# A change to a kernel

A Trainium2 kernel in raw Bass. Each change is traced through the code before it is run; then its result is given, and at the end why.

## The inputs

From the reference program:

~~~python
kernel_name = 'mk_gnn_ffn_d1_gnn_r16_ef57d3'
~~~

The reference program's inputs, by name, type and shape:

~~~text
x: float32 [3125, 256]
src: int32 [53125]
dst: int32 [53125]
edge_type_8: int32 [53125]
L0_gnn_weight: float32 [8, 256, 256]
L0_gnn_bias: float32 [256]
L0_ffn_gate_w: float32 [256, 16]
L0_ffn_gate_b: float32 [16]
L0_ffn_w1: float32 [16, 256, 512]
L0_ffn_w2: float32 [16, 256, 512]
L0_ffn_w3: float32 [16, 512, 256]
~~~

## The kernel

This version passes the check below. Parts that the changes do not touch are left out, as marked.

~~~python
from contextlib import ExitStack
import concourse.bass as bass
from concourse import mybir
F32 = mybir.dt.float32
F32R = mybir.dt.float32r
F16 = mybir.dt.float16
I32 = mybir.dt.int32
ALU = mybir.AluOpType
ACT = mybir.ActivationFunctionType
AX = mybir.AxisListType
P = 128
NODES, DIM, RELS = 3125, 256, 8
EDGES = 53125
EXPERTS, HIDDEN = 16, 512
EPS = 1e-5
KT = DIM // P
HT = HIDDEN // P
TP = 125
TILES = NODES // TP
XN = 6
LOAD = 5
X_LOADS = TILES // LOAD
SPREAD = ((0, 112), (112, TP))
CE = 125
CHUNKS = EDGES // CE
TC = CHUNKS // TILES
GROUPS = ((0, 3), (3, 6), (6, 9), (9, 12), (12, 15), (15, 17))
NG = len(GROUPS)
HALF = NG // 2
GC = 3
EQ, EJ = 85, CHUNKS // 85
HOT = NG
HOT_AHEAD = 3
WIN = 32
KEYS = WIN * RELS
SPAN = 280
MAX_OFF = SPAN - WIN
TK = TP * RELS
BK = SPAN * RELS
GEN_W = 5
GEN_N = TP // GEN_W
SCALE = 2.0 ** 11
LOWEST = -3.0e38
NEVER = -30000.0
RO = RELS * DIM
QW = 512
PAIRS = 2 * NODES
SLOT_TILES = (PAIRS + EXPERTS * P) // P
SLOTS = SLOT_TILES * P
AHEAD = 3
OCT = 8
HALF_OCT = OCT // 2
OCTS = -(-(SLOT_TILES + AHEAD) // OCT)
XS_TILES = OCTS * OCT
ZT = 7
W12 = 2 * KT * HIDDEN
W3 = HT * DIM
YR = 2 * (W12 + W3) // DIM
LAST_PAIRS = 2
FIRST_PART = 21
HOT_TILES = 18
MID_TOKEN = TILES // 2 * TP
E_STEP = 32
# ... lines 64 to 66 left out
def build(nc, x, src, dst, etype, w_rel, b_rel, gate_w, gate_b, w1, w2, w3, out):
    x_tab = nc.dram_tensor("x_tab", (NODES, 2 * DIM), F16, kind="Internal").ap()
    x2_tab = nc.dram_tensor("x2_tab", (NODES, DIM), F32, kind="Internal").ap()
    xs_tab = nc.dram_tensor("xs_tab", (XS_TILES * P, DIM), F32, kind="Internal").ap()
    y_tab = nc.dram_tensor("y_tab", (SLOTS, DIM), F32, kind="Internal").ap()
    with ExitStack() as ctx:
        def sb(name, shape, dt=F32):
            return ctx.enter_context(nc.sbuf_tensor(name, shape, dt))
        def sem(name):
            return ctx.enter_context(nc.semaphore(name))
        ident = sb("ident", [P, P])
        ones = sb("ones", [P, P])
        before = sb("before", [P, P], F16)
# ... lines 80 to 119 left out
        TG = [1, TILES, NG]
# ... lines 121 to 140 left out
        TE = [TP, TILES, EXPERTS]
        ET = [TP, EXPERTS, TILES]
# ... lines 143 to 156 left out
        EE = [TP, EXPERTS, EXPERTS]
# ... lines 158 to 177 left out
        t_rank = sb("t_rank", [1, EXPERTS])
# ... lines 179 to 190 left out
        xsT = operands[:, 0:2 * DIM].rearrange("p (h k n) -> p h k n", h=2, k=KT)
        hidT = operands[:, 2 * DIM:2 * DIM + 2 * HIDDEN].rearrange("p (h k n) -> p h k n", h=2, k=HT)
        hot_room = hot[0:TP, :, :, :].rearrange("p g c k -> p (g c k)")
        got_room = got[0:TP, :, :].rearrange("p c d -> p (c d)")
        got_hots = 2 * (TILES - HOT_TILES) * P
        slot_hot = got_room[:, got_hots:got_hots + 2 * TILES * SLOT_TILES].rearrange("p (n h) -> p n h", h=SLOT_TILES)
        token = sb("token", [P, XS_TILES], I32)
        first_idx = sb("first_idx", [P, 2], I32)
        oct_idx = sb("oct_idx", [P, OCT], I32)
        oct_f = sb("oct_f", [1, EXPERTS])
        oct_r = sb("oct_r", [1, EXPERTS], I32)
        oct_end = sb("oct_end", [1, EXPERTS], I32)
        xg = x_sb[:, 0:OCT, :]
        low_hi = sb("low_hi", [TP, 2, TILES])
# ... lines 205 to 209 left out
        half_f = sb("half_f", [1, 1])
        pairs_i = sb("pairs_i", [1, 1], I32)
        early_i = sb("early_i", [1, 1], I32)
# ... lines 213 to 218 left out
        xs = ffn[:, 2 * HIDDEN + DIM:2 * HIDDEN + 3 * DIM].rearrange("p (s d) -> p s d", s=2)
        ps = ctx.enter_context(nc.psum_tensor("ps", [P, 8, QW], F32))
# ... lines 221 to 291 left out
        token_done = sem("token_done")
        oct_ready = sem("oct_ready")
        oct_got = [sem(f"oct_got{n}") for n in range(2)]
        xs_stored = sem("xs_stored")
        raw_in = [sem(f"raw_in{k}") for k in range(2)]
        first_high = sem("first_high")
        silu_loaded = sem("silu_loaded")
        split_high = sem("split_high")
        split12 = sem("split12")
        split3 = sem("split3")
        slot_free = sem("slot_free")
        xs_first = [sem(f"xs_first{n}") for n in range(2)]
        xs_in = [sem(f"xs_in{n}") for n in range(2)]
        xs_turned = sem("xs_turned")
        xsT_high = sem("xsT_high")
        xsT_ready = sem("xsT_ready")
        up1_done = sem("up1_done")
        up2_done = sem("up2_done")
# ... lines 310 to 323 left out
        WIN_BANK, MSG_BANK, T_BANK, GATE_BANK = (0, 1, 2, 5, 6, 7), 3, 4, 4
        UP_BANK, XS_BANK, HID_BANK, Y_BANK = 0, 2, 3, 4
        SUM_BANK = (5, 6, 7, 0, 1, 2)
        CHOICE_STEPS = 6
        SWEEP_STEPS = 2 * CHOICE_STEPS + 7
        RANK_BANK, LATE_BANK, CODE_BANK, INV_BANK = 0, 2, 6, 5
        tab_stores = -(-SLOT_TILES // ZT)
        def bc(ap, shape, axis):
            return ap.unsqueeze(axis).to_broadcast(shape)
        def buffer(i, n0, n1):
            return sums[:, bass.ds(i % 2, 1), :, :, n0:n1].rearrange("p a k r n -> p (a k r) n")
        def low_hot(k, t):
            n = (t if t < HOT_TILES else t - HOT_TILES) * 2 + k
            return (hot_room if t < HOT_TILES else got_room)[:, n * P:(n + 1) * P]
        rank_at = ps[0:TP, RANK_BANK, 0:FIRST_PART * EXPERTS].rearrange("p (t e) -> p t e", e=EXPERTS)
        late_at = ps[0:TP, LATE_BANK, 0:(TILES + 1 - FIRST_PART) * EXPERTS].rearrange("p (t e) -> p t e", e=EXPERTS)
        def node_tile(i, b, single):
            return nc.s_assert_within(i * single + b, 0, TILES - 1,
                                      skip_runtime_bounds_check_because="single is zero in general sweeps, b in a single one")
        @block.sync
        def _(sp):
            for n in range(X_LOADS):
                if n == 2:
                    for hbm, rows in ((dst, e_dst), (etype, e_typ), (src, e_src)):
                        sp.dma_start(rows, hbm.rearrange("(q e) -> q e", q=EQ)).then_inc(edges_in, 16)
                t0, t1 = n * LOAD, (n + 1) * LOAD
                rows = x[t0 * TP:t1 * TP, :].rearrange("(t p) d -> p t d", p=TP)
                for p0, p1 in SPREAD:
                    sp.dma_start(acc[p0:p1, t0:t1, :], rows[p0:p1, :, :]).then_inc(batch_moved[n], 16)
            sp.dma_start(bias[:, :], b_rel.rearrange("(a d) -> a d", a=1).to_broadcast([P, DIM])).then_inc(small_in, 16)
            sp.dma_start(gw_sb[:, :, :], gate_w.rearrange("(k p) e -> p k e", p=P)).then_inc(small_in, 16)
            sp.dma_start(gb_sb[:, :], gate_b.rearrange("(a d) -> a d", a=1).to_broadcast([P, EXPERTS])).then_inc(small_in, 16)
            sp.dma_start(w_raw, w_rel.rearrange("r (a p) i -> p (r a) i", p=P)).then_inc(w_in, 16)
            for n in range(X_LOADS):
# ... lines 358 to 360 left out
                for p0, p1 in SPREAD:
                    sp.dma_start(rows[p0:p1, :, :], got[p0:p1, c0:c0 + LOAD, :]).then_inc(batch_moved[n], 16)
            sp.wait_ge(zeros_set, 1)
            for n in range(tab_stores):
# ... lines 365 to 368 left out
            def load_expert(i, k, e):
                for hbm, at, n in ((w1, 0, KT), (w2, W12 // 2, KT), (w3, W12, HT)):
                    cols = W3 if hbm is w3 else W12 // 2
                    place = raw[:, k, at:at + cols].rearrange("p (k n) -> p k n", k=n)
                    sp.dma_start(place, hbm[bass.ds(e, 1), :, :].rearrange("a (k p) n -> p (a k) n", p=P)).then_inc(raw_in[k], 16)
            sp.wait_ge(counts_ready, 5)
            visits = sp.value_load(n_visits[0:1, 0:1], min_val=TILES, max_val=TILES * TILES * GEN_W)
            most = TILES * TILES * GEN_W
            before = sp.snap(visits // most * (most - TILES), min_val=0, max_val=most - TILES)
            for n in range(X_LOADS):
# ... lines 379 to 382 left out
                for p0, p1 in SPREAD:
                    sp.dma_start(rows[p0:p1, :, :], x_sb[p0:p1, t0:t1, :]).then_inc(x2_stored, 16)
            sp.wait_ge(tail_clear, visits + 1)
            sp.sem_inc(tiles_begun, 1)
# ... lines 387 to 390 left out
            def store_oct(q):
                for n in range(2):
                    sp.wait_ge(oct_got[n], (q + 1) * HALF_OCT * 16)
                    sp.sem_inc(tiles_begun, 1)
                    sp.dma_start(xs_tab[bass.ds((q * 2 + n) * HALF_OCT * P, HALF_OCT * P), :].rearrange("(t p) d -> p t d", p=P),
                                 xg[:, n * HALF_OCT:(n + 1) * HALF_OCT, :]).then_inc(xs_stored, 16)
                    sp.wait_ge(xs_stored, (q * 2 + n + 2) * 16)
                    sp.sem_inc(tiles_begun, 1)
            sp.sem_inc(xs_stored, 16)
# ... lines 400 to 419 left out
        def _(pool):
            nc.gpsimd.memset(ident[:, :], 0.0).then_inc(pool_const, 1)
            nc.gpsimd.memset(ones[:, :], 1.0).then_inc(pool_const, 1)
            nc.gpsimd.memset(ones_h[:, :], 1.0).then_inc(pool_const, 1)
            pool.wait_ge(pool_const, 3)
            nc.gpsimd.affine_select(out=ident[:, :], in_=ident[:, :], compare_op=ALU.not_equal, fill=1.0, base=0,
                                    pattern=[[-1, P]], channel_multiplier=1).then_inc(const_ready, 1)
            nc.gpsimd.affine_select(out=before[:, :], in_=ones_h[:, :], compare_op=ALU.is_gt, fill=0.0, base=0,
                                    pattern=[[1, P]], channel_multiplier=-1).then_inc(const_ready, 1)
            nc.gpsimd.iota(iota_i[:, :], pattern=[[1, KEYS]], base=0, channel_multiplier=0).then_inc(iota_ready, 1)
            nc.gpsimd.iota(tile_i[:, :, :], pattern=[[1, TILES], [0, NG]], base=0, channel_multiplier=0).then_inc(iota_ready, 1)
            nc.gpsimd.iota(token_i[:, 0:2 * TILES], pattern=[[0, 2], [1, TILES]], base=-(TILES // 2), channel_multiplier=0).then_inc(iota_ready, 1)
            nc.gpsimd.iota(token_i[:, 2 * TILES:], pattern=[[0, 1]], base=0, channel_multiplier=1).then_inc(iota_ready, 1)
            nc.gpsimd.memset(ffn[:, :], 0.0).then_inc(zeros_set, 1)
            nc.gpsimd.memset(logit[:, :, :], 0.0).then_inc(acc_init, 1)
            def gather_turn(n):
                for g, (c0, c1) in enumerate(GROUPS):
                    pool.wait_ge(idx_ready, n * NG + g + 1)
                    pool.sem_inc(gathers_begun, 1)
                    for c in range(c0, c1):
                        nc.gpsimd.indirect_dma_start(
                            got[:, c, :], None, x_tab,
                            bass.IndirectOffsetOnAxis(ap=idx[:, c:c + 1], axis=0)).then_inc(gathered[c], 16)
            for n in range(X_LOADS):
                pool.wait_ge(batch_moved[n], 4 * 16)
# ... lines 445 to 449 left out
            def split_expert(i, k, used):
                e = i * 2 + k
                pool.wait_ge(raw_in[k], (i + 1) * 48)
                for n, (at, cols, free, from_one, done) in enumerate(((0, W12, up2_done, 0, split12), (W12, W3, y_done, 1, split3))):
# ... lines 454 to 458 left out
                    high = part[:, 2 * k, at:at + cols]
                    nc.gpsimd.tensor_scalar(high, whole, 1.0, 0.0, ALU.mult, ALU.add).then_inc(split_high, 1)
                    pool.wait_ge(split_high, (e - 2) * 2 + n + 1)
                    nc.gpsimd.tensor_tensor(part[:, 2 * k + 1, at:at + cols], whole, high.bitcast(F32),
                                            ALU.subtract).then_inc(done, 1)
            def gather_oct(q):
                pool.wait_ge(xs_stored, (q * 2 + 1) * 16)
                pool.sem_inc(slot_free, 1)
                nc.gpsimd.tensor_copy(oct_idx[:, :], token[:, bass.ds(q * OCT, OCT)]).then_inc(oct_ready, 1)
                pool.wait_ge(oct_ready, q + 1)
                pool.sem_inc(slot_free, 1)
                for u in range(OCT):
                    nc.gpsimd.indirect_dma_start(
                        xg[:, u, :], None, x2_tab,
                        bass.IndirectOffsetOnAxis(ap=oct_idx[:, u:u + 1], axis=0)).then_inc(oct_got[u // HALF_OCT], 16)
            pool.wait_ge(token_done, 2)
            pool.wait_ge(tabs_zeroed, tab_stores * 16)
            pool.wait_ge(x2_stored, 2 * X_LOADS * 16)
            for u in range(2):
                nc.gpsimd.indirect_dma_start(
                    xs[:, u, :], None, x2_tab,
                    bass.IndirectOffsetOnAxis(ap=first_idx[:, u:u + 1], axis=0)).then_inc(xs_first[u], 16)
            gather_oct(0)
            pool.wait_ge(owner_done, 4)
            with pool.Fori(1, EXPERTS // 2) as i:
                for k in range(2):
                    begin = pool.value_load(oct_end[0:1, bass.ds(i * 2 + k - 1, 1)], min_val=1, max_val=OCTS)
# ... lines 486 to 492 left out
            last_oct = pool.value_load(oct_end[0:1, EXPERTS - 1:EXPERTS], min_val=1, max_val=OCTS)
            pool.wait_ge(xs_stored, (last_oct * 2 + 1) * 16)
            pool.sem_inc(slot_free, 1)
            def wait_stored(k, t):
                stored = pool.value_load(need[0:1, k, t:t + 1], min_val=16, max_val=(SLOT_TILES + 1) * 16)
                pool.wait_ge(y_stored, stored)
                pool.sem_inc(slot_free, 1)
            for t in range(TILES):
                if t % LOAD == 0:
                    wait_stored(0, t + LOAD - 1)
                nc.gpsimd.indirect_dma_start(
                    y1[:, t, :], None, y_tab,
                    bass.IndirectOffsetOnAxis(ap=pos2[:, 0, t:t + 1], axis=0)).then_inc(y_got[t], 16)
            pool.wait_ge(split12, EXPERTS)
            pool.wait_ge(split3, EXPERTS)
            for t in range(TILES):
# ... lines 509 to 515 left out
                nc.gpsimd.indirect_dma_start(
                    y2[:, t % YR, :], None, y_tab,
                    bass.IndirectOffsetOnAxis(ap=pos2[:, 1, t:t + 1], axis=0)).then_inc(y_got[t], 16)
        @block.scalar
        def _(act):
            for free in (moved_on, tail_clear, x2_kept):
                act.sem_inc(free, 1)
            act.sem_inc(y_stored, 16)
            act.wait_ge(zero_set, 1)
            def spread_x(n):
                t0, t1 = n * LOAD, (n + 1) * LOAD
                act.wait_ge(stats_done, t1)
                nc.scalar.activation(dev[0:TP, t0:t1], mv[0:TP, t0:t1, 1], ACT.Sqrt, bias=eps[0:TP, 1:2], scale=SCALE ** -2).then_inc(dev_done, 1)
            spread_x(0)
            for t in range(TILES):
# ... lines 531 to 546 left out
            def clear_sums(v):
                act.wait_ge(tile_summed, v + 1)
                act.sem_inc(tiles_begun, 1)
                nc.scalar.copy(room[:, 0:KT * BK], zero[:, 0:1].to_broadcast([P, KT * BK])).then_inc(sums_clear, 1)
            def clear_tail(i):
                nc.scalar.copy(buffer(i, SPAN - TP, SPAN), zero[:, 0:1].unsqueeze(1).to_broadcast([P, KT * RELS, TP])).then_inc(tail_clear, 1)
            def spread(v):
                act.wait_ge(stats2_done, v + 1)
                nc.scalar.activation(dev2[0:TP, :], mv2[0:TP, 1:2], ACT.Sqrt, bias=eps[0:TP, 0:1]).then_inc(dev2_done, 1)
            def keep_x2(v, i, b):
                tile = node_tile(i, b, single)
                act.wait_ge(xn2_ready, v + 1)
                nc.scalar.copy(x_sb[0:TP, bass.ds(tile, 1), :].rearrange("p a d -> p (a d)"), xn2[0:TP, :]).then_inc(x2_kept, 1)
                act.wait_ge(x2_turned, v + 2)
                act.wait_ge(gate_done, v + 1)
                nc.scalar.copy(x2T[:, :, :], ps[:, T_BANK, 0:KT * TP].rearrange("p (k n) -> p k n", k=KT)).then_inc(x2T_ready, 1)
            def move_on(v, i, groups):
                act.wait_ge(win_added, groups + NG)
                act.sem_inc(tiles_begun, 1)
                act.wait_ge(tile_summed, v + 1)
                act.sem_inc(tiles_begun, 1)
                nc.scalar.copy(buffer(i + 1, 0, SPAN - TP), buffer(i, TP, SPAN)).then_inc(moved_on, 1)
            def clear_old(v, i):
                act.wait_ge(moved_on, v + 2)
                clear_tail(i)
# ... lines 572 to 604 left out
            def first_weights(k):
                act.wait_ge(raw_in[k], 48)
                nc.scalar.copy(part[:, 2 * k, :], raw[:, k, :]).then_inc(first_high, 1)
            first_weights(0)
            nc.scalar.activation(dev2[0:TP, :], mv2[0:TP, 1:2], ACT.Silu).then_inc(silu_loaded, 1)
            def load_xs(j, s):
                act.wait_ge(xs_stored, (j // HALF_OCT + 2) * 16)
                act.dma_start(xs[:, s, :], xs_tab[bass.ds(j * P, P), :]).then_inc(xs_in[s], 16)
            def high_xs(j, s):
                act.wait_ge(xs_turned, j + 1)
                nc.scalar.copy(xsT[:, 0, :, :], ps[:, XS_BANK, 0:DIM].rearrange("p (k n) -> p k n", k=KT)).then_inc(xsT_high, 1)
                load_xs(j + 2, s)
            def high_hid(j):
                act.wait_ge(hid_turned, j + 1)
                nc.scalar.copy(hidT[:, 0, :, :], ps[:, HID_BANK, :].rearrange("p (k n) -> p k n", k=HT)).then_inc(hidT_high, 1)
            def expert_tile(i, u, first=False):
                j = i * 2 + u
                if not first:
                    act.wait_ge(y_done, j)
                    high_hid(j - 1)
                act.wait_ge(up1_done, j + 1)
                act.wait_ge(hid_ready, j)
                nc.scalar.activation(gate, ps[:, UP_BANK, :], ACT.Silu).then_inc(gate_ready, 1)
                act.wait_ge(up2_done, j + 1)
                high_xs(j + 1, 1 - u)
                if not first:
                    store_y(j - 1)
            def store_y(j):
                act.wait_ge(y_ready, j + 2)
                act.dma_start(y_tab[bass.ds(j * P, P), :], y_sb).then_inc(y_stored, 16)
            act.wait_ge(owner_done, 3)
            act.sem_inc(tiles_begun, 1)
            final_j = act.value_load(final[0:1, 0:1], min_val=0, max_val=SLOT_TILES - 1)
            pairs = act.value_load(pairs_i[0:1, 0:1], min_val=EXPERTS // 2, max_val=SLOT_TILES // 2)
            high_xs(0, 0)
            first_weights(1)
            act.wait_ge(pos_done, 1)
            expert_tile(0, 0, first=True)
            expert_tile(0, 1)
            with act.Fori(1, pairs) as i:
                for u in range(2):
                    expert_tile(i, u)
            act.wait_ge(y_done, final_j + 1)
            high_hid(final_j)
            store_y(final_j)
            act.wait_ge(xs_in[0], (pairs + 1) * 16)
            act.wait_ge(xs_in[1], pairs * 16)
            act.sem_inc(tiles_begun, 1)
            banks = len(SUM_BANK)
            def keep_sum(t):
                act.wait_ge(part_done, t + 1)
                if t >= banks:
                    act.wait_ge(out_ready, t - banks + 1)
                nc.scalar.copy(ps[0:TP, SUM_BANK[t % banks], 0:DIM], acc[:, t, :]).then_inc(first_sum, 1)
# ... lines 659 to 661 left out
            for t in range(TILES):
# ... lines 663 to 665 left out
                act.dma_start(out[t * TP + p0:t * TP + p1, :], acc[p0:p1, t, :]).then_inc(out_stored, 16)
            act.wait_ge(y_stored, (pairs * 2 + 1) * 16)
            act.sem_inc(tiles_begun, 1)
        @block.vector
        def _(dve):
            steps = [0]
            def step(ins):
                steps[0] += 1
                ins.then_inc(vec_step, 1)
                dve.wait_ge(vec_step, steps[0])
# ... lines 676 to 695 left out
            def statistics(n):
                t0, t1 = n * LOAD, (n + 1) * LOAD
                dve.wait_ge(batch_moved[n], 2 * 16)
                for t in range(t0, t1):
                    v.bn_stats(stat[0:TP, t, :], acc[:, t, :]).then_inc(stats_raw, 1)
                for t in range(t0, t1):
                    dve.wait_ge(stats_raw, t + 1)
                    v.bn_aggr(mv[0:TP, t, :], stat[0:TP, t, :]).then_inc(stats_done, 1)
            def scales(n):
                t0, t1 = n * LOAD, (n + 1) * LOAD
                dve.wait_ge(dev_done, n + 1)
                v.reciprocal(rstd[0:TP, t0:t1], dev[0:TP, t0:t1]).then_inc(rstd_raw, 1)
                dve.wait_ge(rstd_raw, n + 1)
                v.scalar_tensor_tensor(out=shift_n[0:TP, t0:t1], in0=mv[0:TP, t0:t1, 0], scalar=-1.0, in1=rstd[0:TP, t0:t1],
                                       op0=ALU.mult, op1=ALU.mult).then_inc(rstd_done, 1)
            def low_row(t):
                dve.wait_ge(xn_ready, t + 1)
                dve.wait_ge(row_high, t + 1)
                row = got[0:TP, t % (3 * LOAD), :]
                v.tensor_tensor(row[:, DIM:], xn[0:TP, t % XN, :], row[:, 0:DIM], ALU.subtract).then_inc(row_low, 1)
            def edge_keys():
                dve.wait_ge(edges_in, 3 * 16)
                step(v.tensor_copy(dst_f, e_dst))
                v.scalar_tensor_tensor(out=key_f, in0=dst_f, scalar=float(RELS), in1=e_typ, op0=ALU.mult, op1=ALU.add)
                v.tensor_copy(src_f, e_src)
                by_chunk = dst_f.rearrange("p (j e) -> p j e", j=EJ)
                v.tensor_reduce(ends[:, 0, :], by_chunk, AX.X, ALU.min)
                v.tensor_reduce(ends[:, 1, :], by_chunk, AX.X, ALU.max).then_inc(edge_rows, 1)
            statistics(0)
            scales(0)
# ... lines 726 to 787 left out
            def one_hots(turn, g):
                for c in range(*GROUPS[g]):
                    v.tensor_scalar(hot[0:CE, g % HOT, c - GROUPS[g][0], :], key_row[0:CE, :], pass0[0:CE, 0:1],
                                    drel[0:CE, bass.ds(turn * TC + c, 1)], ALU.add, ALU.is_equal).then_inc(hot_ready, 1)
            def offsets(turn, half):
                return dve.value_load(packed_i[0:1, bass.ds(turn * 2 + half, 1)], min_val=0, max_val=2 ** 24 - 1)
            second_reg = dve.alloc_register("second_half")
            def add_window(v0, turn, g, w, i, offs):
                n = (v0 + turn) * NG + g
                c0, c1 = GROUPS[g]
                off = ((offs >> (8 * (g % HALF))) & 255) + w * GEN_N
                off = nc.s_assert_within(off, 0, MAX_OFF,
                                         skip_runtime_bounds_check_because="offs is zero in general sweeps, w in a single one")
                dve.wait_ge(group_done, n + 1)
                dve.wait_ge(win_added, n + NG)
                window = sums[:, bass.ds(i % 2, 1), :, :, bass.ds(off, WIN)].rearrange("p a k r n -> p (a k r) n")
                v.tensor_tensor(window, window, ps[:, WIN_BANK[g], :].rearrange("p (q n) -> p q n", n=WIN), ALU.add).then_inc(win_added, 1)
                v.tensor_copy(idx[0:CE, c0:c1], gidx[0:CE, bass.ds((turn + 1) * TC + c0, c1 - c0)]).then_inc(idx_ready, 1)
            def buffer_moved(visit_now):
                dve.wait_ge(moved_on, visit_now + 1)
                dve.wait_ge(tail_clear, visit_now + 1)
            def tile_at(table, tile):
                return table[0:TP, bass.ds(tile, 1), :].rearrange("p a d -> p (a d)")
            def add_tile(n, tile, bank=MSG_BANK):
                dve.wait_ge(tile_summed, n + 2)
                v.scalar_tensor_tensor(out=tile_at(acc, tile), in0=ps[0:TP, bank, 0:DIM], scalar=1.0 / SCALE, in1=tile_at(acc, tile),
                                       op0=ALU.mult, op1=ALU.add).then_inc(acc_added, 1)
                dve.wait_ge(acc_added, n + 2)
                dve.sem_inc(stats2_begun, 1)
                v.bn_stats(stat2[0:TP, :], tile_at(acc, tile)).then_inc(stats2_raw, 1)
                dve.wait_ge(stats2_raw, n + 1)
                dve.sem_inc(stats2_begun, 1)
                v.bn_aggr(mv2[0:TP, :], stat2[0:TP, :]).then_inc(stats2_done, 1)
            def normalize2(n, tile):
                dve.wait_ge(dev2_done, n + 1)
                v.reciprocal(rstd2[0:TP, :], dev2[0:TP, :]).then_inc(rstd2_done, 1)
                dve.wait_ge(rstd2_done, n + 1)
                dve.wait_ge(x2_kept, n + 1)
                dve.wait_ge(x2_turned, n + 1)
                v.tensor_scalar(xn2[0:TP, :], tile_at(acc, tile), mv2[0:TP, 0:1], rstd2[0:TP, 0:1],
                                ALU.subtract, ALU.mult).then_inc(xn2_ready, 1)
            def add_gate_bias(n, tile):
                dve.wait_ge(gate_done, n + 2)
                v.tensor_tensor(tile_at(logit, tile), ps[0:TP, GATE_BANK, 0:EXPERTS], gb_sb[0:TP, :], ALU.add).then_inc(logit_done, 1)
            def in_sweep(sweep):
                count = [0]
                def then(ins):
                    count[0] += 1
                    ins.then_inc(choice_step, 1)
                    dve.wait_ge(choice_step, sweep * SWEEP_STEPS + count[0])
                    dve.sem_inc(stats2_begun, 1)
                return then
# ... lines 840 to 866 left out
            def low_hots(t0, t1):
                for t in range(t0, t1):
                    for k in range(2):
                        last = v.tensor_scalar(low_hot(k, t), lane_row[0:TP, :], low_f[:, k, t:t + 1], value[:, t:t + 1],
                                               ALU.is_equal, ALU.mult)
                return last
            def add_bias(n):
                rows = acc[:, n * LOAD:(n + 1) * LOAD, :]
                v.scalar_tensor_tensor(out=rows, in0=bc(bias_ps, [TP, LOAD, DIM], 1), scalar=first_pass[0:TP, 0:1],
                                       in1=rows, op0=ALU.mult, op1=ALU.add).then_inc(bias_added, 1)
            def turn(v0, i, b, w, parts=True, norm=True, last=False, then=None):
                groups = [(i, g) for g in range(HALF, NG)] + ([] if last else [(i + 1, g) for g in range(HALF)])
                coming = groups[HOT_AHEAD:]
# ... lines 880 to 922 left out
            with dve.Fori(0, tiles_n) as b:
                with dve.Fori(0, wins_n) as w:
# ... lines 925 to 955 left out
                    v.memset(first_pass[:, :], 0.0)
                    v.tensor_scalar(pass0[:, :], pass0[:, :], float(GEN_N * RELS), None, ALU.add).then_inc(pass_ready, 1)
                    dve.wait_ge(pass_ready, b * GEN_W + w + 1)
            dve.wait_ge(logit_done, visits + 1)
# ... lines 960 to 985 left out
            step(v.tensor_reduce(code_at[:, :], e_code[:, :], AX.X, ALU.add))
            v.tensor_scalar(code_diag[:, :], ident[0:TP, 0:SLOT_TILES], code_at[:, 0:1], None, ALU.mult).then_inc(own_summed, 1)
            lanes(FIRST_PART, TILES, step)
            low_hots(16, 18)
            dve.wait_ge(code_spread, 1)
            step(v.tensor_copy(code_row[:, :], ps[0:TP, CODE_BANK, 0:SLOT_TILES]))
            PAIR = [TP, TILES, SLOT_TILES]
            for k in range(2):
                v.tensor_tensor(slot_hot[:, k * TILES:(k + 1) * TILES, :], bc(code[:, k, :], PAIR, 2),
                                bc(code_row[:, :], PAIR, 1), ALU.is_equal).then_inc(inv_hots, 1)
            low_hots(18, TILES).then_inc(inv_hots, 1)
            dve.wait_ge(x2_stored, 2 * X_LOADS * 16)
            dve.wait_ge(inv_summed, 1)
            v.tensor_scalar(first_idx[:, :], ps[:, INV_BANK, 0:2], float(MID_TOKEN), None, ALU.add).then_inc(token_done, 1)
            v.tensor_scalar(token[:, 0:SLOT_TILES], ps[:, INV_BANK, 0:SLOT_TILES], float(MID_TOKEN), None, ALU.add).then_inc(token_done, 1)
            dve.wait_ge(own_turned, 1)
            v.tensor_scalar(owner[:, 0:SLOT_TILES], ps[0:1, UP_BANK + 1, 0:SLOT_TILES], -1.0, None, ALU.add).then_inc(owner_done, 1)
            step(v.tensor_reduce(half_f[:, :], t_incl[0:1, :], AX.X, ALU.max))
            step(v.tensor_scalar(end_i[:, :], half_f[:, :], 1.0, None, ALU.add))
            step(v.tensor_scalar(pairs_i[:, :], end_i[:, :], 1, None, ALU.logical_shift_right))
            step(v.tensor_copy(half_f[:, :], pairs_i[:, :]))
            v.tensor_scalar(early_i[:, :], half_f[:, :], float(-LAST_PAIRS), None, ALU.add)
            v.memset(owner[:, SLOT_TILES:], 0).then_inc(owner_done, 1)
            v.tensor_scalar(final[:, :], half_f[:, :], 2.0, -1.0, ALU.mult, ALU.add).then_inc(owner_done, 1)
            def split_first(k, which):
                dve.wait_ge(first_high, k + 1)
                for at, cols, done in which:
                    v.tensor_tensor(part[:, 2 * k + 1, at:at + cols], raw[:, k, at:at + cols],
                                    part[:, 2 * k, at:at + cols].bitcast(F32), ALU.subtract).then_inc(done, 1)
            UP_PARTS, DOWN_PART = (0, W12, split12), (W12, W3, split3)
            split_first(0, (UP_PARTS,))
            dve.wait_ge(owner_done, 3)
            def positions():
                for hot_k in (hot1, hot2):
                    step(v.tensor_tensor(hot_k, hot_k, bc(t_off[:, :], TE, 1), ALU.mult))
                for k, hot_k in enumerate((hot1, hot2)):
                    step(v.tensor_reduce(pos_f[:, k, :], hot_k, AX.X, ALU.add))
                step(v.tensor_tensor(pos_f[:, :, :], pos_f[:, :, :], high_i[:, :, :], ALU.add))
                v.scalar_tensor_tensor(out=pos_f[:, :, :], in0=pos_f[:, :, :], scalar=float(P), in1=low_f[:, :, :],
                                       op0=ALU.mult, op1=ALU.add).then_inc(pos_done, 1)
                dve.wait_ge(pos_done, 1)
            SQUARE = [1, EXPERTS, EXPERTS]
            e_row = iota[0:1, 0:EXPERTS]
            def order_tables():
                dve.wait_ge(tail_clear, visits + 1)
                dve.sem_inc(stats2_begun, 1)
                step(v.tensor_reduce(rank[:, :], smaller[0:1, :, :], AX.X, ALU.add))
                step(v.tensor_tensor(same, bc(rank[:, :], SQUARE, 1), bc(e_row, SQUARE, 2), ALU.is_equal))
                step(v.tensor_tensor(below_1, same, bc(e_row, SQUARE, 1), ALU.mult))
                step(v.tensor_reduce(order_f[:, :], below_1, AX.X, ALU.add))
                v.tensor_copy(order[:, :], order_f[:, :]).then_inc(order_done, 1)
            def oct_tables():
                step(v.tensor_tensor(below_1, same, bc(t_incl[0:1, :], SQUARE, 1), ALU.mult))
                step(v.tensor_reduce(t_rank[:, :], below_1, AX.X, ALU.add))
                v.tensor_copy(t_end[:, :], t_rank[:, :])
                v.tensor_scalar(oct_f[:, EXPERTS - 1:], t_rank[:, EXPERTS - 1:EXPERTS], float(OCT + AHEAD), None, ALU.add)
                step(v.tensor_scalar(oct_f[:, 0:EXPERTS - 1], t_rank[:, 0:EXPERTS - 1], float(OCT - 1), None, ALU.add))
                step(v.tensor_copy(oct_r[:, :], oct_f[:, :]))
                step(v.tensor_scalar(oct_end[:, :], oct_r[:, :], OCT.bit_length() - 1, None, ALU.logical_shift_right))
                v.memset(oct_end[:, 0:2], 1).then_inc(owner_done, 1)
            def low_xs(j):
                dve.wait_ge(xsT_high, j + 1)
                v.tensor_tensor(xsT[:, 1, :, :], ps[:, XS_BANK, 0:DIM].rearrange("p (k n) -> p k n", k=KT),
                                xsT[:, 0, :, :].bitcast(F32), ALU.subtract).then_inc(xsT_ready, 1)
            def copy_y(j):
                dve.wait_ge(y_done, j + 2)
                dve.wait_ge(y_stored, (j + 1) * 16)
                v.tensor_copy(y_sb, ps[:, Y_BANK, 0:DIM]).then_inc(y_ready, 1)
            def low_hid(j):
                dve.wait_ge(hidT_high, j + 1)
                v.tensor_tensor(hidT[:, 1, :, :], ps[:, HID_BANK, :].rearrange("p (k n) -> p k n", k=HT),
                                hidT[:, 0, :, :].bitcast(F32), ALU.subtract).then_inc(hidT_ready, 1)
            def expert_tile(i, u, first=False):
                j = i * 2 + u
                if not first:
                    low_hid(j - 1)
                dve.wait_ge(gate_ready, j + 1)
                dve.wait_ge(up2_done, j + 1)
                dve.wait_ge(hid_turned, j)
                v.tensor_tensor(hid, gate, ps[:, UP_BANK + 1, :], ALU.mult).then_inc(hid_ready, 1)
                low_xs(j + 1)
                if not first:
                    copy_y(j - 1)
# ... lines 1069 to 1093 left out
            TILE_ROW = [1, TILES, EXPERTS]
# ... lines 1095 to 1105 left out
            def add_first(t):
                dve.wait_ge(y_got[t], 16)
                v.scalar_tensor_tensor(out=acc[:, t, :], in0=y1[0:TP, t, :], scalar=wts2[:, 0, t:t + 1],
                                       in1=acc[:, t, :], op0=ALU.mult, op1=ALU.add).then_inc(part_done, 1)
# ... lines 1110 to 1126 left out
        def _(pe):
# ... lines 1128 to 1130 left out
            PE_ONLY = bass.OrderedEngineSet([pe.engine])
# ... lines 1132 to 1141 left out
            def turn_weights(n):
                k, rp = n // 4, n % 4
                for a in range(4):
                    last = nc.tensor.transpose(ps[:, 5 + n % 3, a * P:(a + 1) * P], w_raw[:, rp * 4 + a, k * P:(k + 1) * P], ident[:, :])
                last.then_inc(w_turned, 1)
# ... lines 1147 to 1150 left out
            pe.wait_ge(first_ready, 1)
            mm(ps[:, 4, 0:CHUNKS + 1], ones[0:1, :], first_line, start=True, stop=True).then_inc(first_spread, 1)
            def window(v0, turn, g):
                c0, c1 = GROUPS[g]
                pe.wait_ge(win_added, (v0 + turn) * NG + g + 1)
                pe.wait_ge(hot_ready, (v0 + turn) * TC + c1)
                for c in range(c0, c1):
                    pe.wait_ge(gathered[c], (v0 + turn + 1) * 16)
                for k in range(KT):
                    for c in range(c0, c1):
                        for a in range(2):
                            last = mm(ps[:, WIN_BANK[g], k * KEYS:(k + 1) * KEYS], got[0:CE, c, a * DIM + k * P:a * DIM + (k + 1) * P],
                                      hot[0:CE, g % HOT, c - c0, :], start=(c == c0 and a == 0), stop=(c == c1 - 1 and a == 1))
                last.then_inc(group_done, 1)
            def messages(n, at, groups, bank=MSG_BANK):
                pe.wait_ge(win_added, groups + NG)
                pe.wait_ge(acc_added, n + 1)
                for k in range(KT):
                    for r in range(RELS):
                        last = mm(ps[:, bank, 0:DIM], sums[:, at, k, r, 0:P],
                                  wT[:, k, r * DIM:(r + 1) * DIM],
                                  start=(r == 0 and k == 0), stop=(r == RELS - 1 and k == KT - 1))
                last.then_inc(tile_summed, 1)
# ... lines 1174 to 1186 left out
            def turn_x2(n):
                pe.wait_ge(xn2_ready, n + 1)
                pe.wait_ge(logit_done, n + 1)
                for k in range(KT):
                    last = nc.tensor.transpose(ps[:, T_BANK, k * TP:(k + 1) * TP], xn2[0:TP, k * P:(k + 1) * P], ident[0:TP, 0:TP])
                last.then_inc(x2_turned, 1)
            def gate_logits(n):
                pe.wait_ge(x2T_ready, n + 1)
                for k in range(KT):
                    last = mm(ps[0:TP, GATE_BANK, 0:EXPERTS], x2T[:, k, :], gw_sb[:, k, :], start=(k == 0), stop=(k == KT - 1))
                last.then_inc(gate_done, 1)
# ... lines 1198 to 1202 left out
            with pe.Fori(0, tiles_n) as b:
                with pe.Fori(0, wins_n) as w:
# ... lines 1205 to 1207 left out
                    for g in range(HALF):
                        window(v0, 1, g)
                    def turn(i, at, norm=True):
                        window(v0, i, 3)
                        window(v0, i, 4)
                        window(v0, i, 5)
                        if norm:
                            turn_x2(v0 + i - 2)
                        window(v0, i + 1, 0)
                        if norm:
                            gate_logits(v0 + i - 2)
                        messages(v0 + i - 1, 1 - at, (v0 + i) * NG + HALF)
                        window(v0, i + 1, 1)
                        window(v0, i + 1, 2)
# ... lines 1222 to 1242 left out
            pe.wait_ge(own_summed, 1)
            mm(ps[0:TP, CODE_BANK, 0:SLOT_TILES], ones_h[0:TP, 0:TP], code_diag[:, :], start=True, stop=True).then_inc(code_spread, 1)
            nc.tensor.transpose(ps[0:1, UP_BANK + 1, 0:TP], own_at[:, 0:1], ident[0:TP, 0:TP]).then_inc(own_turned, 1)
            by_hots = ([(k, t) for k in range(2) for t in range(HOT_TILES)] + [(k, t) for k in range(2) for t in range(HOT_TILES, TILES)])
            for n, (k, t) in enumerate(by_hots):
# ... lines 1248 to 1250 left out
                    pe.wait_ge(inv_hots, 3)
                last = mm(ps[:, INV_BANK, 0:SLOT_TILES], low_hot(k, t), slot_hot[:, k * TILES + t, :],
                          start=(n == 0), stop=(n == 2 * TILES - 1))
            last.then_inc(inv_summed, 1)
            pe.wait_ge(upto_kept, 2)
            pe.wait_ge(owner_done, 3)
            def turn_xs(i, u, first=False):
                if first:
                    pe.wait_ge(xs_first[u], 16)
                else:
                    pe.wait_ge(xs_in[u], i * 16)
                for k in range(KT):
                    last = nc.tensor.transpose(ps[:, XS_BANK, k * P:(k + 1) * P], xs[:, u, k * P:(k + 1) * P], ident[:, :])
                last.then_inc(xs_turned, 1)
            PARTS = ((0, 0), (0, 1), (1, 0))
            def place(e):
                return pe.snap(e % 2 * 2, min_val=0, max_val=2)
            def down(j, e):
                at = place(e)
                pe.wait_ge(split3, e + 1)
                pe.wait_ge(y_ready, j + 1)
                pe.wait_ge(hidT_ready, j + 1)
                for k in range(HT):
                    for a, b in PARTS:
                        last = mm(ps[:, Y_BANK, 0:DIM], hidT[:, a, k, :],
                                  part3[:, bass.ds(at + b, 1), k, :].rearrange("p a n -> p (a n)"),
                                  start=(k == 0 and a + b == 0), stop=(k == HT - 1 and a == 1))
                last.then_inc(y_done, 1)
# ... lines 1279 to 1282 left out
            def owner_at(register, j):
                pe.reg_load(loaded, owner[0:1, bass.ds(j, 1)])
                pe.reg_alu(register, loaded, 0, ALU.max)
            def up(j, at, w, done):
                for k in range(KT):
                    for a, b in PARTS:
                        last = mm(ps[:, UP_BANK + w, :], xsT[:, a, k, :],
                                  part12[:, bass.ds(at + b, 1), w, k, :].rearrange("p a n -> p (a n)"),
                                  start=(k == 0 and a + b == 0), stop=(k == KT - 1 and a == 1))
                last.then_inc(done, 1)
            def turn_hid(j):
                pe.wait_ge(hid_ready, j + 1)
                for k in range(HT):
                    last = nc.tensor.transpose(ps[:, HID_BANK, k * P:(k + 1) * P], hid[:, k * P:(k + 1) * P], ident[:, :])
                last.then_inc(hid_turned, 1)
            def expert_tile(i, u, first=False):
                j = i * 2 + u
                if not first:
                    turn_hid(j - 1)
                e = pe.snap(this, min_val=0, max_val=EXPERTS - 1)
                at = place(e)
                pe.wait_ge(split12, e + 1)
                pe.wait_ge(gate_ready, j)
                pe.wait_ge(xsT_ready, j + 1)
                up(j, at, 0, up1_done)
                up(j, at, 1, up2_done)
                owner_at(coming, j + 1)
                turn_xs(i + u, 1 - u, first=first)
                if not first:
                    down(j - 1, pe.snap(prev, min_val=0, max_val=EXPERTS - 1))
                pe.reg_mov(prev, this)
                pe.reg_mov(this, coming)
            final_j = pe.value_load(final[0:1, 0:1], min_val=0, max_val=SLOT_TILES - 1)
            pairs = pe.value_load(pairs_i[0:1, 0:1], min_val=EXPERTS // 2, max_val=SLOT_TILES // 2)
            owner_at(this, 0)
            turn_xs(0, 0, first=True)
            expert_tile(0, 0, first=True)
            expert_tile(0, 1)
            with pe.Fori(1, pairs) as i:
                for u in range(2):
                    expert_tile(i, u)
            turn_hid(final_j)
            down(final_j, pe.snap(prev, min_val=0, max_val=EXPERTS - 1))
_INS = ["x", "src", "dst", "edge_type_8", "L0_gnn_weight", "L0_gnn_bias", "L0_ffn_gate_w", "L0_ffn_gate_b",
        "L0_ffn_w1", "L0_ffn_w2", "L0_ffn_w3"]
def kernel(**inputs):
# ... lines 1329 to 1333 left out
    for name in _INS:
        a = np.ascontiguousarray(inputs[name])
        arrays[f"in_{name}"] = a
        args.append(nc.dram_tensor(f"in_{name}", a.shape, mybir.dt.from_np(a.dtype), kind="ExternalInput").ap())
    out = nc.dram_tensor("out", (NODES, DIM), F32, kind="ExternalOutput").ap()
# ... lines 1339 to 1341 left out
~~~

## The check

Each version is built for the chip and then run in the instruction-level simulator with its race detector on. The run must end, and the outputs must be finite and agree with the reference within bounds. A version can fail by a data race, a semaphore race, a deadlock, NaN or inf, wrong values, a read of memory that it has not written, or a refusal by the build. The simulator fills memory that was never written with NaN and refuses most reads of bytes that still belong to an earlier tile. The race detector takes semaphore waits and drains, with what follows from them, as order. Queue order serves between TensorE's matmuls and transposes, except in the row-tile case below; on another engine it does not order a compute instruction's write after an earlier compute instruction's read, whatever the distance. It also counts as data races, when nothing orders them, two engines on one PSUM bank and 32-partition quadrant, reads included; two matmuls from different row tiles of one tiling mode into one bank and quadrant; and two Pool instructions in which different Q7 cores both read or both write the same 16 partitions, the cores being counted from each operand's start partition. A wait on an engine's compute instruction covers its earlier compute instructions. Most reads of SBUF or PSUM bytes last written under another tensor's name are refused, padding included.

## Change 1, to the kernel above

~~~diff
--- before.py
+++ after.py
@@ -47,10 +47,10 @@
 PAIRS = 2 * NODES
 SLOT_TILES = (PAIRS + EXPERTS * P) // P
 SLOTS = SLOT_TILES * P
-AHEAD = 3
+DIRECT = 4
 OCT = 8
 HALF_OCT = OCT // 2
-OCTS = -(-(SLOT_TILES + AHEAD) // OCT)
+OCTS = -(-(SLOT_TILES + 2 - DIRECT) // OCT)
 XS_TILES = OCTS * OCT
 ZT = 7
 W12 = 2 * KT * HIDDEN
@@ -194,8 +194,9 @@
         got_room = got[0:TP, :, :].rearrange("p c d -> p (c d)")
         got_hots = 2 * (TILES - HOT_TILES) * P
         slot_hot = got_room[:, got_hots:got_hots + 2 * TILES * SLOT_TILES].rearrange("p (n h) -> p n h", h=SLOT_TILES)
-        token = sb("token", [P, XS_TILES], I32)
-        first_idx = sb("first_idx", [P, 2], I32)
+        token = sb("token", [P, XS_TILES + DIRECT], I32)
+        first_idx = sb("first_idx", [P, DIRECT], I32)
+        xs_ahead = sb("xs_ahead", [P, DIRECT - 2, DIM])
         oct_idx = sb("oct_idx", [P, OCT], I32)
         oct_f = sb("oct_f", [1, EXPERTS])
         oct_r = sb("oct_r", [1, EXPERTS], I32)
@@ -300,7 +301,7 @@
         split12 = sem("split12")
         split3 = sem("split3")
         slot_free = sem("slot_free")
-        xs_first = [sem(f"xs_first{n}") for n in range(2)]
+        xs_first = [sem(f"xs_first{n}") for n in range(DIRECT)]
         xs_in = [sem(f"xs_in{n}") for n in range(2)]
         xs_turned = sem("xs_turned")
         xsT_high = sem("xsT_high")
@@ -464,7 +465,7 @@
             def gather_oct(q):
                 pool.wait_ge(xs_stored, (q * 2 + 1) * 16)
                 pool.sem_inc(slot_free, 1)
-                nc.gpsimd.tensor_copy(oct_idx[:, :], token[:, bass.ds(q * OCT, OCT)]).then_inc(oct_ready, 1)
+                nc.gpsimd.tensor_copy(oct_idx[:, :], token[:, bass.ds(q * OCT + DIRECT, OCT)]).then_inc(oct_ready, 1)
                 pool.wait_ge(oct_ready, q + 1)
                 pool.sem_inc(slot_free, 1)
                 for u in range(OCT):
@@ -474,9 +475,9 @@
             pool.wait_ge(token_done, 2)
             pool.wait_ge(tabs_zeroed, tab_stores * 16)
             pool.wait_ge(x2_stored, 2 * X_LOADS * 16)
-            for u in range(2):
+            for u in range(DIRECT):
                 nc.gpsimd.indirect_dma_start(
-                    xs[:, u, :], None, x2_tab,
+                    xs[:, u, :] if u < 2 else xs_ahead[:, u - 2, :], None, x2_tab,
                     bass.IndirectOffsetOnAxis(ap=first_idx[:, u:u + 1], axis=0)).then_inc(xs_first[u], 16)
             gather_oct(0)
             pool.wait_ge(owner_done, 4)
@@ -521,6 +522,8 @@
             for free in (moved_on, tail_clear, x2_kept):
                 act.sem_inc(free, 1)
             act.sem_inc(y_stored, 16)
+            for n in range(2):
+                act.sem_inc(xs_in[n], (n + 1) * 16)
             act.wait_ge(zero_set, 1)
             def spread_x(n):
                 t0, t1 = n * LOAD, (n + 1) * LOAD
@@ -608,16 +611,18 @@
             first_weights(0)
             nc.scalar.activation(dev2[0:TP, :], mv2[0:TP, 1:2], ACT.Silu).then_inc(silu_loaded, 1)
             def load_xs(j, s):
-                act.wait_ge(xs_stored, (j // HALF_OCT + 2) * 16)
-                act.dma_start(xs[:, s, :], xs_tab[bass.ds(j * P, P), :]).then_inc(xs_in[s], 16)
-            def high_xs(j, s):
+                act.wait_ge(xs_stored, (j // HALF_OCT + 1) * 16)
+                at = nc.s_assert_within(j - DIRECT, 0, XS_TILES - 1, skip_runtime_bounds_check_because="pairs are counted from 1")
+                act.dma_start(xs[:, s, :], xs_tab[bass.ds(at * P, P), :]).then_inc(xs_in[s], 16)
+            def high_xs(j, s, load=True):
                 act.wait_ge(xs_turned, j + 1)
                 nc.scalar.copy(xsT[:, 0, :, :], ps[:, XS_BANK, 0:DIM].rearrange("p (k n) -> p k n", k=KT)).then_inc(xsT_high, 1)
-                load_xs(j + 2, s)
+                if load:
+                    load_xs(j + 2, s)
             def high_hid(j):
                 act.wait_ge(hid_turned, j + 1)
                 nc.scalar.copy(hidT[:, 0, :, :], ps[:, HID_BANK, :].rearrange("p (k n) -> p k n", k=HT)).then_inc(hidT_high, 1)
-            def expert_tile(i, u, first=False):
+            def expert_tile(i, u, first=False, load=True):
                 j = i * 2 + u
                 if not first:
                     act.wait_ge(y_done, j)
@@ -626,7 +631,7 @@
                 act.wait_ge(hid_ready, j)
                 nc.scalar.activation(gate, ps[:, UP_BANK, :], ACT.Silu).then_inc(gate_ready, 1)
                 act.wait_ge(up2_done, j + 1)
-                high_xs(j + 1, 1 - u)
+                high_xs(j + 1, 1 - u, load=load and not first)
                 if not first:
                     store_y(j - 1)
             def store_y(j):
@@ -636,18 +641,21 @@
             act.sem_inc(tiles_begun, 1)
             final_j = act.value_load(final[0:1, 0:1], min_val=0, max_val=SLOT_TILES - 1)
             pairs = act.value_load(pairs_i[0:1, 0:1], min_val=EXPERTS // 2, max_val=SLOT_TILES // 2)
-            high_xs(0, 0)
+            early = act.value_load(early_i[0:1, 0:1], min_val=EXPERTS // 2 - LAST_PAIRS, max_val=SLOT_TILES // 2 - LAST_PAIRS)
+            high_xs(0, 0, load=False)
             first_weights(1)
             act.wait_ge(pos_done, 1)
             expert_tile(0, 0, first=True)
             expert_tile(0, 1)
-            with act.Fori(1, pairs) as i:
+            with act.Fori(1, early + (LAST_PAIRS - 1)) as i:
                 for u in range(2):
                     expert_tile(i, u)
+            for u in range(2):
+                expert_tile(early + (LAST_PAIRS - 1), u, load=False)
             act.wait_ge(y_done, final_j + 1)
             high_hid(final_j)
             store_y(final_j)
-            act.wait_ge(xs_in[0], (pairs + 1) * 16)
+            act.wait_ge(xs_in[0], pairs * 16)
             act.wait_ge(xs_in[1], pairs * 16)
             act.sem_inc(tiles_begun, 1)
             banks = len(SUM_BANK)
@@ -996,7 +1004,7 @@
             low_hots(18, TILES).then_inc(inv_hots, 1)
             dve.wait_ge(x2_stored, 2 * X_LOADS * 16)
             dve.wait_ge(inv_summed, 1)
-            v.tensor_scalar(first_idx[:, :], ps[:, INV_BANK, 0:2], float(MID_TOKEN), None, ALU.add).then_inc(token_done, 1)
+            v.tensor_scalar(first_idx[:, :], ps[:, INV_BANK, 0:DIRECT], float(MID_TOKEN), None, ALU.add).then_inc(token_done, 1)
             v.tensor_scalar(token[:, 0:SLOT_TILES], ps[:, INV_BANK, 0:SLOT_TILES], float(MID_TOKEN), None, ALU.add).then_inc(token_done, 1)
             dve.wait_ge(own_turned, 1)
             v.tensor_scalar(owner[:, 0:SLOT_TILES], ps[0:1, UP_BANK + 1, 0:SLOT_TILES], -1.0, None, ALU.add).then_inc(owner_done, 1)
@@ -1038,8 +1046,8 @@
                 step(v.tensor_tensor(below_1, same, bc(t_incl[0:1, :], SQUARE, 1), ALU.mult))
                 step(v.tensor_reduce(t_rank[:, :], below_1, AX.X, ALU.add))
                 v.tensor_copy(t_end[:, :], t_rank[:, :])
-                v.tensor_scalar(oct_f[:, EXPERTS - 1:], t_rank[:, EXPERTS - 1:EXPERTS], float(OCT + AHEAD), None, ALU.add)
-                step(v.tensor_scalar(oct_f[:, 0:EXPERTS - 1], t_rank[:, 0:EXPERTS - 1], float(OCT - 1), None, ALU.add))
+                v.tensor_scalar(oct_f[:, EXPERTS - 1:], half_f[:, :], 2.0, float(OCT - DIRECT), ALU.mult, ALU.add)
+                step(v.tensor_scalar(oct_f[:, 0:EXPERTS - 1], t_rank[:, 0:EXPERTS - 1], float(OCT - 1 - DIRECT), float(OCT), ALU.add, ALU.max))
                 step(v.tensor_copy(oct_r[:, :], oct_f[:, :]))
                 step(v.tensor_scalar(oct_end[:, :], oct_r[:, :], OCT.bit_length() - 1, None, ALU.logical_shift_right))
                 v.memset(oct_end[:, 0:2], 1).then_inc(owner_done, 1)
@@ -1254,13 +1262,14 @@
             last.then_inc(inv_summed, 1)
             pe.wait_ge(upto_kept, 2)
             pe.wait_ge(owner_done, 3)
-            def turn_xs(i, u, first=False):
-                if first:
-                    pe.wait_ge(xs_first[u], 16)
+            def turn_xs(i, u, direct=False):
+                if direct:
+                    pe.wait_ge(xs_first[2 * i + u], 16)
                 else:
-                    pe.wait_ge(xs_in[u], i * 16)
+                    pe.wait_ge(xs_in[u], (i + u) * 16)
+                rows = xs_ahead if direct and i else xs
                 for k in range(KT):
-                    last = nc.tensor.transpose(ps[:, XS_BANK, k * P:(k + 1) * P], xs[:, u, k * P:(k + 1) * P], ident[:, :])
+                    last = nc.tensor.transpose(ps[:, XS_BANK, k * P:(k + 1) * P], rows[:, u, k * P:(k + 1) * P], ident[:, :])
                 last.then_inc(xs_turned, 1)
             PARTS = ((0, 0), (0, 1), (1, 0))
             def place(e):
@@ -1295,7 +1304,7 @@
                 for k in range(HT):
                     last = nc.tensor.transpose(ps[:, HID_BANK, k * P:(k + 1) * P], hid[:, k * P:(k + 1) * P], ident[:, :])
                 last.then_inc(hid_turned, 1)
-            def expert_tile(i, u, first=False):
+            def expert_tile(i, u, first=False, direct=False):
                 j = i * 2 + u
                 if not first:
                     turn_hid(j - 1)
@@ -1307,7 +1316,7 @@
                 up(j, at, 0, up1_done)
                 up(j, at, 1, up2_done)
                 owner_at(coming, j + 1)
-                turn_xs(i + u, 1 - u, first=first)
+                turn_xs(i + u, 1 - u, direct=direct)
                 if not first:
                     down(j - 1, pe.snap(prev, min_val=0, max_val=EXPERTS - 1))
                 pe.reg_mov(prev, this)
@@ -1315,10 +1324,12 @@
             final_j = pe.value_load(final[0:1, 0:1], min_val=0, max_val=SLOT_TILES - 1)
             pairs = pe.value_load(pairs_i[0:1, 0:1], min_val=EXPERTS // 2, max_val=SLOT_TILES // 2)
             owner_at(this, 0)
-            turn_xs(0, 0, first=True)
-            expert_tile(0, 0, first=True)
-            expert_tile(0, 1)
-            with pe.Fori(1, pairs) as i:
+            turn_xs(0, 0, direct=True)
+            expert_tile(0, 0, first=True, direct=True)
+            expert_tile(0, 1, direct=True)
+            expert_tile(1, 0, direct=True)
+            expert_tile(1, 1)
+            with pe.Fori(2, pairs) as i:
                 for u in range(2):
                     expert_tile(i, u)
             turn_hid(final_j)
~~~

### Trace

1. The hunks, in order.
   - Constants: `AHEAD` becomes `DIRECT = 4`. SLOT_TILES = (6250+2048)//128 = 64. OCTS goes from ceil(67/8) = 9 to ceil(62/8) = 8, and XS_TILES from 72 to 64.
   - `token` is [128, 68], `first_idx` [128, 4], and `xs_ahead` [128, 2, 256] is new.
   - `xs_first` has four semaphores.
   - `gather_oct` reads token columns from `q * OCT + DIRECT`.
   - Pool gathers four direct tiles.
   - ACT increments `xs_in` by 16 and 32 at its start.
   - `load_xs`, `high_xs` and ACT's `expert_tile` get new waits, a new index and a `load` flag.
   - ACT's loop is split through `early`, and its final wait on `xs_in[0]` changes.
   - DVE fills four columns of `first_idx`, and `oct_f` is computed anew.
   - PE: `turn_xs` takes `direct`, pair 1 is peeled, and the loop starts at 2.

2. Does `xs_tab` hold the tile that is loaded? `gather_oct(q)` takes tokens 8q+4 to 8q+11, and `store_oct` puts them in xs_tab tiles 8q to 8q+7. Tile j therefore lies at j−4, which is `at`. For j=4, at=0; for j=13, at=9, whose token column is 13. The mapping agrees.

3. Is the store awaited? `sp.sem_inc(xs_stored, 16)` comes first, and half h ends at (h+2)*16. Tile j lies in half j//4−1, so (j//4+1)*16 is needed, exactly the new wait. For j=4 that is 32, after half 0. For j=64 it is 272, and eight octs give (16+1)*16 = 272.

4. Which loads does ACT issue? `high_xs(0, 0, load=False)` issues none. Tile (0,0) passes `load and not first`, so it issues none. Tile (0,1) calls high_xs(2,0) and loads tile 4 into slot 0. In the loop, i=1, u=0 loads tile 5 into slot 1, and u=1 loads tile 6 into slot 0. `early` is pairs−2, so the loop ends at i = pairs−2 and its last load is tile 2·pairs. The peeled pair pairs−1 loads nothing. Loads are 4 to 2·pairs.

5. Do the `xs_in` counts match PE? In `expert_tile(i,u)`, turn_xs gets (i+u, 1−u), so the non-direct wait is (i+1)*16.
   - Tile 4, from expert_tile(1,1): xs_in[0] ≥ 32, which is the initial 16 plus one load.
   - Tile 5, from (2,0): xs_in[1] ≥ 48, which is 32 plus one load.
   - Tile 6, from (2,1): xs_in[0] ≥ 48, which is 16 plus two loads.
   - The last, tile 2·pairs: xs_in[0] ≥ pairs*16, from pairs−1 loads plus 16.
   
   Slot 1 has pairs−2 loads plus 32, again pairs*16. Both final ACT waits are therefore reachable and exact.

6. Can two loads on one `xs_in` be in flight together, so that a wait passes on the wrong 16? The load of tile j+2 follows `act.wait_ge(xs_turned, j + 1)`, and PE transposed tile j only after its own load had completed. Each semaphore has one load outstanding, as the Trainium skill's DMA page asks of an in-flight slot. That page also wants a DMA semaphore at 0 at first DMA use, yet `y_stored` and `xs_stored` are preset in the same manner and the unchanged version passes with them. ACT's preset stands ahead of its loads in its own stream and never exceeds what the waits subtract, so no PE wait passes early: the lowest needs 32 and 48 against presets of 16 and 32.

7. Can the load of tile 4 overwrite tile 0 or race Pool's gather? It follows xs_turned ≥ 3; PE read xs[:,0] for tile 0 after `xs_first[0]`, so gather and read are both ordered before it. For slot 1, tile 5 follows xs_turned ≥ 4, which covers tile 1.

8. New buffer `xs_ahead`: who writes it first? Pool's gathers u=2 and 3 do, on xs_first[2] and [3]. PE's turn_xs(1,0,direct) waits xs_first[2] and reads `rows[:, 0]`; turn_xs(1,1,direct) waits xs_first[3] and reads `rows[:, 1]`. With `direct` false, `direct and i` short-circuits and never tests a register. Nothing overwrites `xs_ahead`.

9. `first_idx` columns 2:4: DVE reads INV_BANK 0:4 after `inv_summed`; the matmuls fill 64 columns. A single PSUM input and an int32 SBUF output are legal, and Pool waits `token_done` ≥ 2.

10. Token columns 64 to 67: with last_oct 8, q=7 reads columns 60 to 67, within the width of 68. The printed write covers 0:64. Who fills the tail is in left-out lines, and the unchanged version, where it has nine octs, also reads past 64 at its last oct. It cannot be settled from the printed lines whether that write follows the tensor's new width.

11. `oct_end`. The last entry is (2·pairs + 4) >> 3. The greatest tile loaded sits at 2·pairs−4, so floor((2·pairs−4)/8)+1 octs are needed, the same number. For pairs=32: 68>>3 = 8 = OCTS. For pairs=25: 54>>3 = 6, and tile 46 is in oct 5. Other entries are max(t+3, 8)>>3, that is ceil((t−4)/8) but at least 1, so they never fall below the memset's 1. At t=63 the value is 8. The last is never below its predecessor. `half_f` holds pairs since `step(v.tensor_copy(half_f, pairs_i))`, and `oct_tables` is defined, hence called, after that. Its unstepped write into oct_f[15] is covered by the following step.

12. Can Pool block on weights while ACT awaits an oct that Pool has not gathered? To finish `down` of tile j, PE needs high_hid(j), which ACT runs after its load of j+3. Pool's coverage after expert rank e is 4 + 8·ceil((t−4)/8), at least t, as 8·ceil(t/8) was before. The guaranteed floor is unchanged, but the rounding differs. The order of gathers against `split_expert` is in left-out lines, and with about 390 pairs per expert the experts span about three or four tiles each. The next experts' tiles supply the slack of three unless one is very small. This stays a residual risk.

13. Start-up: PE runs tiles 0 to 3 without `xs_tab`. ACT first needs oct 0 for tile 4, and `gather_oct(0)` comes before Pool's wait on owner_done 4. No cycle there.

14. `early_i` is written before the `owner_done` increments on DVE, and ACT waits `owner_done` ≥ 3 before loading it. Store indices in the peeled pair reach at most 62 of 64. The last `at` is 60, inside the asserted 0 to 63.

15. Space: `xs_ahead` adds 2048 bytes per partition, `token` gives back 16 and `first_idx` takes 8. Total and semaphore count cannot be formed. No printed use of `AHEAD` remains; left-out lines cannot be checked.

16. Weighing: counts, indices and slot reuse agree at the first trips, in the middle and at the end. The riskiest new access is the load of tile 4 over slot 0, closed by `act.wait_ge(xs_turned, j + 1)`. What remains is the unseen token tail, the space, and the gather rounding. The forecast is a pass.

Verdict before the run: it passes the check (chance of passing: 79 in 100).

### Result

The version passed the check. It also gave the right result on a Trainium2 chip.

## Why change 1 passed

A near version deadlocked:

~~~text
DeadlockException: Deadlock detected!
simulate(): machine quiescent with 6 timeline(s) still parked — deadlock:
  The program has branches, so an instruction said to be still to come may never run.
  Core 0: ACT is stuck at I-6177 (FusedRegOps, just before kernel.py:613): xs_stored (Sem195) is 240 and must be >= 256. Everything found on this core that adds to it has run; SP I-374 (DMACopy, kernel.py:396) is the last in program order.
  Core 0: SP is stuck at I-388 (DMACopy, kernel.py:418): out_ready (Sem250) is 0 and must be >= 1. DVE I-3946 (TensorScalarPtr, kernel.py:1126) would add 1, but comes 5 instructions after I-3936, where DVE is stuck; 24 more instructions would add to it.
[cut]
~~~

From that version to this one (the hunks that bear on the fault; 3 others are left out):

~~~diff
--- before.py
+++ after.py
@@ -620,5 +623,5 @@
                 act.wait_ge(hid_turned, j + 1)
                 nc.scalar.copy(hidT[:, 0, :, :], ps[:, HID_BANK, :].rearrange("p (k n) -> p k n", k=HT)).then_inc(hidT_high, 1)
-            def expert_tile(i, u, first=False):
+            def expert_tile(i, u, first=False, load=True):
                 j = i * 2 + u
                 if not first:
@@ -629,5 +632,5 @@
                 nc.scalar.activation(gate, ps[:, UP_BANK, :], ACT.Silu).then_inc(gate_ready, 1)
                 act.wait_ge(up2_done, j + 1)
-                high_xs(j + 1, 1 - u, load=not first)
+                high_xs(j + 1, 1 - u, load=load and not first)
                 if not first:
                     store_y(j - 1)
@@ -639,4 +642,5 @@
             final_j = act.value_load(final[0:1, 0:1], min_val=0, max_val=SLOT_TILES - 1)
             pairs = act.value_load(pairs_i[0:1, 0:1], min_val=EXPERTS // 2, max_val=SLOT_TILES // 2)
+            early = act.value_load(early_i[0:1, 0:1], min_val=EXPERTS // 2 - LAST_PAIRS, max_val=SLOT_TILES // 2 - LAST_PAIRS)
             high_xs(0, 0, load=False)
             first_weights(1)
@@ -644,12 +648,14 @@
             expert_tile(0, 0, first=True)
             expert_tile(0, 1)
-            with act.Fori(1, pairs) as i:
+            with act.Fori(1, early + (LAST_PAIRS - 1)) as i:
                 for u in range(2):
                     expert_tile(i, u)
+            for u in range(2):
+                expert_tile(early + (LAST_PAIRS - 1), u, load=False)
             act.wait_ge(y_done, final_j + 1)
             high_hid(final_j)
             store_y(final_j)
             act.wait_ge(xs_in[0], pairs * 16)
-            act.wait_ge(xs_in[1], (pairs - 1) * 16)
+            act.wait_ge(xs_in[1], pairs * 16)
             act.sem_inc(tiles_begun, 1)
             banks = len(SUM_BANK)
@@ -1041,5 +1047,5 @@
                 step(v.tensor_reduce(t_rank[:, :], below_1, AX.X, ALU.add))
                 v.tensor_copy(t_end[:, :], t_rank[:, :])
-                v.tensor_scalar(oct_f[:, EXPERTS - 1:], half_f[:, :], 2.0, float(OCT + 1 - DIRECT), ALU.mult, ALU.add)
+                v.tensor_scalar(oct_f[:, EXPERTS - 1:], half_f[:, :], 2.0, float(OCT - DIRECT), ALU.mult, ALU.add)
                 step(v.tensor_scalar(oct_f[:, 0:EXPERTS - 1], t_rank[:, 0:EXPERTS - 1], float(OCT - 1 - DIRECT), float(OCT), ALU.add, ALU.max))
                 step(v.tensor_copy(oct_r[:, :], oct_f[:, :]))
~~~

The fragile place is the tail: the last tile ACT loads must lie in an oct that Pool gathers. Here the peeled pair runs with `load=False`, so the last load comes from tile 2·pairs−3 and is tile 2·pairs, at 2·pairs−4 in `xs_tab`. That needs floor((2·pairs−4)/8)+1 octs, and `half_f[:, :], 2.0, float(OCT - DIRECT)` gives (2·pairs+4) >> 3, the same number for every `pairs`. The rule comes from the code: a wait must not exceed what the stores add.

The near version loaded in every pair of the loop, up to tile 2·pairs+2. That needs (2·pairs+6) >> 3 octs, while `float(OCT + 1 - DIRECT)` gave (2·pairs+5) >> 3. The two differ only where 2·pairs+6 is a multiple of 8.

The message shows `xs_stored` at 240: the initial 16 plus fourteen halves, so seven octs. The wait for 256 belongs to a tile from 60 to 63. Only pairs = 29 fits, an inference: 63 >> 3 = 7, tile 60 loaded, eight octs needed.

With that count this version's last load is tile 58. It waits for (14+1)*16 = 240, and 62 >> 3 = 7 octs supply exactly that.

The trace in hindsight. The forecast was right. Steps 4 and 11 decided it: the last load is tile 2·pairs, and the last `oct_end` covers it exactly. Step 14 is false in "written before the `owner_done` increments": one of them, on `owner[:, 0:SLOT_TILES]`, precedes `early_i`; the second and third follow it, and ACT waits for 3.

Steps 10 and 15 rested on left-out lines; step 12 rested on left-out lines and a guess at tile counts. The pass settles space and the gather order for this input. With the inferred 29 pairs Pool reads token columns up to 59, so the tail of step 10 is not read; a routing with eight octs was not run.

To carry over. When a change shifts how far ahead a consumer loads from a table filled in batches, compare the last index it loads with the batch count as formulas in the run-time size, and test sizes at a batch boundary.
